# A change to a kernel

A Trainium2 kernel in raw Bass. Each change is traced through the code before it is run; then its result is given, and at the end why.

## The inputs

From the reference program:

~~~python
kernel_name = 'mk_sandwich_d1_jaxref_r4_a225a8'
_drawn_inputs = setup_inputs
def setup_inputs(seed: int=0):
    np.random.seed(seed)
    _w = jnp.asarray
    def _L0_attn_setup():
        import jax, jax.numpy as jnp
        import numpy as np
        import math
        B, N, D, H = (8, 1024, 256, 16)
        DH = D // H
        key = jax.random.key(seed)
        k1, k2, k3, k4 = jax.random.split(key, 4)
        s = 1.0 / math.sqrt(D)
        return {'x': jax.random.normal(k1, (B, N, D), dtype=jnp.float32), 'Wqk': jax.random.normal(k2, (D, D), dtype=jnp.float32) * s, 'Wv': jax.random.normal(k3, (D, D), dtype=jnp.float32) * s, 'Wo': jax.random.normal(k4, (D, D), dtype=jnp.float32) * s, 'tau': jnp.ones((H, 1, 1), dtype=jnp.float32)}
    _L0_attn_in = _L0_attn_setup()
    def _L0_ffn_setup():
        import jax, jax.numpy as jnp
        import numpy as np
        import math
        D_MODEL = 256
        D_FF = 1024
        NUM_EXPERTS = 8
        NUM_SHARED = 1
        E_ROUTED = NUM_EXPERTS - NUM_SHARED
        TOP_K = 2
        CAP_FACTOR = 1.25
        B, S = (4, 512)
        T = B * S
        CAPACITY = math.ceil(CAP_FACTOR * T * TOP_K / E_ROUTED)
        SHARED_SCALE = 1.0
        def _layernorm(x, g, b, eps=1e-05):
            mu = jnp.mean(x, axis=-1, keepdims=True)
            var = jnp.mean((x - mu) ** 2, axis=-1, keepdims=True)
            return (x - mu) * jax.lax.rsqrt(var + eps) * g + b
        key = jax.random.key(seed)
        ks = jax.random.split(key, 10)
        s = 0.02
        return {'x': jax.random.normal(ks[0], (B, S, D_MODEL), dtype=jnp.float32), 'ln_g': jnp.ones((D_MODEL,), jnp.float32), 'ln_b': jnp.zeros((D_MODEL,), jnp.float32), 'Wr': jax.random.normal(ks[1], (D_MODEL, E_ROUTED), jnp.float32) * s, 'W1': jax.random.normal(ks[2], (E_ROUTED, D_MODEL, D_FF), jnp.float32) * s, 'W3': jax.random.normal(ks[3], (E_ROUTED, D_MODEL, D_FF), jnp.float32) * s, 'W2': jax.random.normal(ks[4], (E_ROUTED, D_FF, D_MODEL), jnp.float32) * s, 'W1s': jax.random.normal(ks[5], (D_MODEL, D_FF), jnp.float32) * s, 'W3s': jax.random.normal(ks[6], (D_MODEL, D_FF), jnp.float32) * s, 'W2s': jax.random.normal(ks[7], (D_FF, D_MODEL), jnp.float32) * s}
    _L0_ffn_in = _L0_ffn_setup()
    _d = {'L0_attn_x': _L0_attn_in['x'], 'L0_attn_Wqk': _L0_attn_in['Wqk'], 'L0_attn_Wv': _L0_attn_in['Wv'], 'L0_attn_Wo': _L0_attn_in['Wo'], 'L0_attn_tau': _L0_attn_in['tau'], 'L0_ffn_ln_g': _L0_ffn_in['ln_g'], 'L0_ffn_ln_b': _L0_ffn_in['ln_b'], 'L0_ffn_Wr': _L0_ffn_in['Wr'], 'L0_ffn_W1': _L0_ffn_in['W1'], 'L0_ffn_W3': _L0_ffn_in['W3'], 'L0_ffn_W2': _L0_ffn_in['W2'], 'L0_ffn_W1s': _L0_ffn_in['W1s'], 'L0_ffn_W3s': _L0_ffn_in['W3s'], 'L0_ffn_W2s': _L0_ffn_in['W2s']}
    _x0 = _d['L0_attn_x']
    _d['L0_attn_x'] = jax.random.normal(jax.random.fold_in(jax.random.key(seed), 1), (4, 2048, 256), dtype=_x0.dtype)
    del _x0
    return _d
def setup_inputs(seed=0):
    import zlib
    import numpy as np
    out = dict(_drawn_inputs(seed))
    spreads = {'L0_attn_tau': (1.0, 0.2), 'L0_ffn_ln_g': (1.0, 0.2), 'L0_ffn_ln_b': (0.0, 0.1)}
    factors = {}
    for name, (base, spread) in spreads.items():
        noise = np.random.default_rng([zlib.crc32(name.encode()), seed]).standard_normal(out[name].shape)
        drawn = base * np.exp(spread * noise) if base else spread * noise
        out[name] = jnp.asarray(drawn.astype(out[name].dtype))
    for name, factor in factors.items():
        out[name] = (out[name] * factor).astype(out[name].dtype)
    return out
~~~

## The kernel

This version passes the check below. Parts that the changes do not touch are left out, as marked.

~~~python
from contextlib import ExitStack
import numpy as np
import concourse.bass as bass
from concourse import mybir
ALU = mybir.AluOpType
ACT = mybir.ActivationFunctionType
AX = mybir.AxisListType
F32 = mybir.dt.float32
F32R = mybir.dt.float32r
BF16 = mybir.dt.bfloat16
I32 = mybir.dt.int32
U32 = mybir.dt.uint32
P = 128
EPS = 1e-5
BIG = 3.0e38
OPEN = 4
# ... lines 17 to 20 left out
        self.eng, self.sem, self.base, self.n = eng, sem, base, 0
# ... lines 22 to 29 left out
def sandwich_kernel(nc, x_in, Wqk, Wv, Wo, tau, ln_g, ln_b, Wr, W1, W3, W2, W1s, W3s, W2s, x_turned, out):
    B, N, D = x_in.shape
# ... lines 32 to 34 left out
    KC = D // P
    HB = P // DH
    F = W1s.shape[1]
# ... lines 38 to 40 left out
    GT = 4
    GW = GT * P
    NT = T // P
    NG = T // GW
    GB = N // GW
    TB = N // P
    ST = -(-CAP // P)
# ... lines 48 to 62 left out
    x_t = by_row(x_in.rearrange("b n d -> (b n) d"))
# ... lines 64 to 73 left out
    with ExitStack() as ctx:
        def sb(name, shape, dt=F32):
            return ctx.enter_context(nc.sbuf_tensor("sb_" + name, shape, dt))
        def sem(name):
            return ctx.enter_context(nc.semaphore(name))
        bank = [ctx.enter_context(nc.psum_tensor(f"bank{i}", [P, 512], F32)) for i in range(8)]
        ident = sb("ident", [P, P])
        onesb = sb("onesb", [P, P], BF16)
# ... lines 82 to 84 left out
        slot = sb("slot", [P, ST])
# ... lines 86 to 92 left out
        mhalf = sb("mhalf", [P, GT])
# ... lines 94 to 96 left out
        wvT, wo = wvo[:, 0, :, :], wvo[:, 1, :, :]
        wr = sb("wr", [P, KC, QUAD])
        gcol = sb("gcol", [P, KC])
        bcol = sb("bcol", [P, KC])
        taus = sb("taus", [P, KC])
        wup_hi = [sb(f"wup_hi{s}", [P, 2, KC, F], F32R) for s in range(2)]
        wup_lo = [sb(f"wup_lo{s}", [P, 2, KC, F], F32R) for s in range(2)]
# ... lines 104 to 109 left out
        xin = sb("xin", [P, 2, GT, D])
        xn = sb("xn", [P, GT, D])
        ln_o = sb("ln_o", [P, GT, D])
        xnorm = [xn, ln_o]
        x2 = sb("x2", [P, 2, GT, D])
# ... lines 115 to 122 left out
        ysb = sb("ysb", [P, 2, GT, D])
        hfull = sb("hfull", [P, KC, GW])
        h_hi = sb("h_hi", [P, 2, KC, GW], F32R)
        h_lo = sb("h_lo", [P, 2, KC, GW], F32R)
# ... lines 127 to 131 left out
        stage_first = [rowsf[:, 0:GT * D], rowsf[:, GT * D:2 * GT * D], flat4(ysb[:, 0, :, :])]
        stage_later = [flat4(xin[:, 0, :, :]), flat4(xin[:, 1, :, :]), flat4(xn[:, :, :])]
        turned_at = lambda b, q: ((hfull[:, :, :], act[:, 0:KC, :])[q] if b == 0 and q < 2 else
# ... lines 135 to 140 stand in the diff
                  by_tile(early[:, 0:GT * D]), wvo[:, :, :, :].rearrange("p a k d -> p (a k) d"),
                  x2[:, 0, :, :], x2[:, 1, :, :], ln_o[:, :, :], by_tile(own[:, 0:GT * D]),
                  by_tile(rowsf[:, 0:GT * D]), ysb[:, 1, :, :],
                  hfull[:, :, :].rearrange("p k (t d) -> p (k t) d", d=D)]
        close_x = by_tile(rowsf[:, GT * D:2 * GT * D])
        st = sb("st", [P, GT, 6])
# ... lines 147 to 153 stand in the diff
        mvB = sb("mvB", [P, GT, 2])
        rstdB = sb("rstdB", [P, GT])
# ... lines 156 to 163 left out
        gf, tsb = by_tile(own[:, 0:KC * D]), by_tile(own[:, KC * D:2 * KC * D])
# ... lines 165 to 208 left out
        wv_in = sem("wv_in")
        const_in = sem("const_in")
        vec_in = sem("vec_in")
        tau_in = sem("tau_in")
        const_ok = sem("const_ok")
        tau_ok = sem("tau_ok")
        wvT_ps = sem("wvT_ps")
        wvT_ok = sem("wvT_ok")
        x_in_s = [sem(f"x_in{i}") for i in range(2)]
        a_chain = sem("a_chain")
        a_var = sem("a_var")
# ... lines 220 to 225 stand in the diff
        xthi_ok = sem("xthi_ok")
        xtlo_ok = sem("xtlo_ok")
# ... lines 228 to 237 left out
        first_hi = sem("first_hi")
        first_lo = sem("first_lo")
# ... lines 240 to 245 left out
        xres_in = [sem(f"xres_in{i}") for i in range(2)]
# ... lines 247 to 252 left out
        ut_ps = sem("ut_ps")
        hT_ok = sem("hT_ok")
# ... lines 255 to 272 left out
        w_lo = sem("w_lo")
# ... lines 274 to 280 left out
        hhi_ok = sem("hhi_ok")
        hlo_ok = sem("hlo_ok")
        a_ps = sem("a_ps")
        b_ps = sem("b_ps")
# ... lines 285 to 325 left out
        def shared_chunk(b, j, wide=False):
            c = Chunk(b * GB + j, (j + HELD) % 2, 0, [P] * GT, b * H_LOADS + 16 * j, PIECES, wide=wide)
            c.stored = b * (8 * GB) + 16 * (j // 2)
            return c
# ... lines 330 to 365 left out
        CLOSE = NG - 1
# ... lines 367 to 370 left out
        BEFORE = 56
        END = 2 * FM * FIRST
        schedule = [[] for _ in range(BEFORE + END)]
        def put(b, origin, q, names):
            for name, at in names:
                schedule[BEFORE + origin + at].append((name, b, q))
        X_STEPS = (("x_stats", 0), ("x_norm", 3), ("x_high", 4), ("x_part", 5), ("x_gram", 7))
        T_STEPS = (("x_turned", (13, 16, 18, 20)), ("x_keep", (16, 18, 21, 23)), ("x_low", (17, 19, 22, 24)))
# ... lines 379 to 385 stand in the diff
                       (0, 1, 2, 2, 3, 3, 4, 5, 6, 6, 7, 8, 9, 9, 10, 10, 11))
        O_STEPS = (("o_mix", 0), ("o_stats", 1), ("o_norm", 3), ("o_apply", 3), ("o_add", 5), ("u_stats", 7),
                   ("u_norm", 9), ("u_turn0", 11), ("u_turn1", 12), ("u_route", 14), ("u_copy", 15))
        O_NAMES = [name for name, _ in O_STEPS]
        R_NAMES = ("r_top", "r_next", "u_count", "u_slot", "u_place")
        def put_routing(b, origin, pairs, firsts, apart):
            for pair in range(2):
                put(b, origin, pair, zip(R_NAMES, pairs[pair]))
            for q in range(GB):
                put(b, origin, q, [(f"u_send{t}", firsts[q] + apart * t) for t in range(GT)])
        for name, places in X_FIRST_AT:
# ... lines 397 to 406 stand in the diff
        put(0, -BEFORE, 0, [("blank_row", 24)])
        put(0, -BEFORE, 0, [("silu_ready", 38)])
        for q, places in enumerate(((-14, -13, -12, -12, -11, -10, -8, -7, -6, 1, 2),
# ... lines 410 to 435 left out
        def opens(b, q):
            return b == 0 and q == 0
        def attend(steps, place):
            for name, b, q in schedule[BEFORE + place]:
                if name in steps:
                    steps[name](b, q)
# ... lines 442 to 449 stand in the diff
                sp.sem_inc(opened, OPEN)
            def load_piece(w, j, up, dn, stage):
                if not (isinstance(w, int) and w == 0 and j < 3):
                    sp.wait_ge(w_lo, w * PIECES + (j - 2))
                    sp.sem_inc(sp_go, 1)
                if j < 4:
                    src = up[j // 2][(j % 2) * P:(j % 2 + 1) * P, :]
                    dst = stage[j % 3]
                else:
                    src = dn[j - 4]
                    dst = stage[j % 3]
                sp.dma_start(dst, src).then_inc(stage_in[j % 3], 16)
            def load_x(b, q):
                sp.dma_start(xin[:, q % 2, :, :], x_t[b * GB + q]).then_inc(x_in_s[q % 2], 16)
            def load_turned(b, q):
                if b == 0 and q < 2:
                    return
                if b > 0 and q > 1:
                    sp.wait_ge(xtlo_ok, b * GB + (q - 1))
                    sp.sem_inc(sp_go, 1)
                sp.wait_ge(xn_ok, OPEN + b * GB + (q % 2 + 3))
                sp.sem_inc(sp_go, 1)
                sp.dma_start(turned_at(b, q).rearrange("p k n -> p (k n)"), x_turned[b * GB + q]).then_inc(xT_in[q], 16)
            def first_x(b, q):
                for k in range(2):
                    sp.wait_ge(xtlo_ok, b * GB - 1 + k)
                    sp.sem_inc(sp_go, 1)
# ... lines 477 to 499 left out
            def store_h(b, q):
                if q > 0:
                    sp.wait_ge(hT_ok, OPEN + b * (2 * GB) + (2 * q + 2))
                    sp.sem_inc(sp_go, 1)
# ... lines 504 to 506 left out
            def w_next(b, j):
                if j == 0:
                    for done, count in ((xn_ok, OPEN + NG), (xlo_ok, OPEN + NG - GB), (xtlo_ok, NG)):
                        sp.wait_ge(done, count)
                        sp.sem_inc(sp_go, 1)
# ... lines 512 to 514 left out
            steps = {"x_turned": load_turned, "x_first": first_x, "x_norm": next_x, "m_dots": first_res, "u_stats": store_x2, "u_turn0": next_res,
                     "u_turn1": store_h, "blank_row": blank_row, "w_load": w_load, "w_next": w_next}
            def load_h(b, j):
                n = b * GB + j
                sp.wait_ge(h_out, OPEN + b * H_LOADS + 16 * j)
                sp.sem_inc(sp_go, 1)
                sp.wait_ge(hlo_ok, n)
                sp.sem_inc(sp_go, 1)
                if j == 1:
                    sp.wait_ge(lg_ps, OPEN + b * GB + 1)
                    sp.sem_inc(sp_go, 1)
                sp.dma_start(flat_h(hfull), hT_d[n]).then_inc(h_in, 16)
            def store_y(b, j):
                sp.wait_ge(y_sb, OPEN + b * GB + (j + 1))
                sp.sem_inc(sp_go, 1)
# ... lines 530 to 540 stand in the diff
            w_load(0, 0)
            for q in range(2):
                sp.dma_start(turned_at(0, q).rearrange("p k n -> p (k n)"), x_turned[q]).then_inc(xT_in[q], 16)
            weight(wo, Wo, const_in)
            for j in (1, 2):
                w_load(0, j)
            sp.wait_ge(const_ok, 1)
            sp.dma_start(wr[:, :, 0:E], Wr.rearrange("(k p) n -> p k n", p=P)).then_inc(vec_in, 16)
            with nc.allow_non_contiguous_dma(reason="vectors of 256 values"):
                for dst, src in ((gcol, ln_g), (bcol, ln_b)):
                    sp.dma_start(dst[:, :], src.rearrange("(k p) -> p k", p=P)).then_inc(vec_in, 16)
                for h in range(HB):
                    src = tau.rearrange("(k h) a b -> (a b) h k", h=HB)[:, h, :]
                    sp.dma_start(taus[h * DH:(h + 1) * DH, :], src.broadcast_to([DH, KC])).then_inc(tau_in, 16)
            sp.wait_ge(const_ok, NCONST)
# ... lines 556 to 609 left out
        def _(pool):
# ... lines 611 to 650 left out
            made(v.affine_select(out=headmask[:, :, :], in_=headmask[:, :, :], compare_op=ALU.is_ge, fill=0.0,
                                 base=DH - 1, pattern=[[DH, HB], [0, DH]], channel_multiplier=-1))
# ... lines 653 to 659 stand in the diff
            def u_rstd(b, q):
                pool.wait_ge(b_var2, b * GB + (q + 1))
                v.tensor_tensor(rstd2[:, :], ve2[:, :], mhalf[:, :], ALU.pow).then_inc(b_rstd2, 1)
            def u_send(t):
                def step(b, q):
                    if t == 0:
# ... lines 666 to 670 left out
                        pool.sem_inc(pool_go, 1)
# ... lines 672 to 678 left out
            steps = {"x_stats": x_rstd, "o_stats": o_rstd, "u_stats": u_rstd, "zero_row": zero_row,
# ... lines 680 to 758 left out
            def last_sum(g):
                pool.wait_ge(t_act, g + 1)
                pool.sem_inc(pool_go, 1)
                y = last_y[g % TY]
                pool.indirect_dma_start(out_near, bass.IndirectOffsetOnAxis(ap=outidx[:, GROUP[g]:GROUP[g] + 1], axis=0),
                                        flat4(y), None, compute_op=ALU.add).then_inc(t_out[g % TY], 16)
            for g in range(NG):
                pool.wait_ge(t_var, g + 1)
                v.tensor_tensor(t_scale[g % SLOTS], t_ve[g % SLOTS], mhalf[:, :], ALU.pow).then_inc(t_rstd, 1)
                if g == 0:
# ... lines 769 to 771 left out
                    pool.sem_inc(pool_go, 1)
# ... lines 773 to 775 left out
                    for late in range(CLOSE - 3, CLOSE):
                        last_sum(late)
# ... lines 778 to 783 stand in the diff
                s.activation(xx[q % 2][:, :, 0, :], xnorm[q % 2][:, :, :], ACT.Copy).then_inc(xhi_ok, 1)
            def x_keep(b, q):
                cols = slice(q * GW, (q + 1) * GW)
                act_e.wait_ge(xT_in[q], 16 * (b + 1))
                act_e.wait_ge(o_ok, OPEN + (b - 1) * GB + (q + 1))
                s.activation(xT_hi[:, :, cols], turned_at(b, q), ACT.Copy).then_inc(xthi_ok, 1)
            def m_step(dst, src, ready, count, func=ACT.Copy):
                def step(b, q):
                    act_e.wait_ge(ready, b * (MP if ready is m_pe else MD) + count)
                    s.activation(dst, src, func).then_inc(m_act, 1)
                return step
            def m_gram(b, q):
                act_e.wait_ge(g_done, OPEN + b * GB + GB)
                act_e.wait_ge(x2_ok, OPEN + b * GB)
                if b == 0:
                    s.activation(gf[:, 0, :], bank[4][:, 0:D], ACT.Copy).then_inc(m_act, 1)
                    return
                s.activation(gs[:, 0, :], bank[4][:, :], ACT.Copy)
                s.activation(gs[:, 1, P:2 * D], bank[5][:, P:2 * D], ACT.Copy).then_inc(m_act, 1)
            def m_halves(dst, banks, ready, order):
                def step(b, q):
                    for n, k in enumerate(order):
                        act_e.wait_ge(m_pe, b * MP + ready + n)
                        s.activation(dst[:, k, :], bank[banks[k]][:, 0:D], ACT.Copy).then_inc(m_act, 1)
                return step
            def o_apply(b, q):
                act_e.wait_ge(b_nb, b * GB + (q + 1))
                act_e.wait_ge(x2_ok, OPEN + b * GB + q)
                for t in range(GT):
                    ins = s.activation(ln_o[:, t, :], bank[o_bank(b, q) + t // 2][:, (t % 2) * D:(t % 2 + 1) * D],
                                       ACT.Identity, scale=rstdB[:, t:t + 1], bias=nbiasB[:, t:t + 1])
# ... lines 815 to 839 stand in the diff
                     "m_high": m_halves(m_hi, (4, 5), 8, (0, 1)),
                     "o_apply": o_apply, "u_turn0": u_keep(0), "u_turn1": u_keep(1)}
            def prep(c, k):
                if c.expert is not None:
                    act_e.wait_ge(ht_ps, OPEN + c.x * 2 + (k + 1))
                    act_e.wait_ge(hlo_ok, c.n)
                    s.activation(hfull[:, k, 0:c.w], bank[7][:, 0:c.w], ACT.Identity,
                                 scale=gcol[:, k:k + 1], bias=bcol[:, k:k + 1]).then_inc(hf_ok, 1)
                if k == KC - 1:
                    if c.expert is not None:
                        act_e.wait_ge(hf_ok, c.x * 2 + 2)
                    elif c.held or c.n % GB:
                        act_e.wait_ge(h_in, c.landed)
                    else:
                        act_e.wait_ge(hT_ok, OPEN + c.n * 2 + 2)
                    if not (isinstance(c.n, int) and c.n == 0):
                        act_e.wait_ge(b_ps, OPEN + (c.n - 1) * FM)
                    s.activation(chunk_h(h_hi, c), chunk_from(c), ACT.Copy).then_inc(hhi_ok, 1)
            def high_piece(w, j, wset, stage):
# ... lines 859 to 864 left out
                hi, lo, src = piece(j, wset, stage)
# ... lines 866 to 871 left out
            def take_y(c):
# ... lines 873 to 880 left out
                else:
                    act_e.wait_ge(y_out[c.slot], OPEN + 16 * stored(c.slot))
                    act_e.wait_ge(ysb_free[c.slot], c.expert + 1)
# ... lines 884 to 889 left out
            def body(prev, c, nxt, between=lambda place: None):
                for m in range(FM):
                    if m == (1 if hurried(prev, c) else BEHIND) and prev is not None:
                        take_y(prev)
                    act_e.wait_ge(a_ps, c.n * FM + (m + 1))
# ... lines 895 to 902 left out
                    elif prev is not None:
                        high(prev, FM - 1)
                    if m in (4, 5) and nxt is not None:
                        prep(nxt, m - 4)
                    if ending:
# ... lines 908 to 924 stand in the diff
            steps["w_high"] = lambda b, j: high_piece(1, j, 1, stage_later)
            for prev, c, nxt in first_chunks():
                body(prev, c, nxt, lambda place: attend(steps, 2 * FM * c.n + place))
# ... lines 928 to 933 left out
            def last_norm(g, half):
# ... lines 935 to 937 left out
                for t in range(2 * half, 2 * half + 2):
                    ins = s.activation(y[:, t, :], y[:, t, :], ACT.Identity,
                                       scale=t_scale[g % SLOTS][:, t:t + 1], bias=t_bias[g % SLOTS][:, t:t + 1])
# ... lines 941 to 951 left out
            for t in range(GT // 2):
                ins = s.activation(last_y[CLOSE % TY][:, t, :], last_y[CLOSE % TY][:, t, :], ACT.Identity,
                                   scale=t_scale[CLOSE % SLOTS][:, t:t + 1], bias=t_bias[CLOSE % SLOTS][:, t:t + 1])
            ins.then_inc(t_act, 1)
        @block.tensor
        def _(pe):
            t_ = nc.tensor
            def three(o, a_hi, a_lo, b_hi, b_lo, start, stop):
                t_.matmul(o, a_lo, b_hi, start=start, stop=False, skip_group_check=True)
                t_.matmul(o, a_hi, b_lo, start=False, stop=False, skip_group_check=True)
                return t_.matmul(o, a_hi, b_hi, start=False, stop=stop, skip_group_check=True)
            def x_gram(b, q):
                if b > 0:
                    pe.wait_ge(xlo_ok, OPEN + (b - 1) * GB + (q + 1))
# ... lines 966 to 975 stand in the diff
                        else:
                            a, o, c = xx[q % 2][:, t, :, :].rearrange("p h d -> p (h d)"), k * P, 2 * D
                        ins = t_.matmul(bank[4 + k][:, o:c], a[:, k * P:(k + 1) * P], a[:, o:c],
                                        start=(q == 0 and t == 0), stop=(q == GB - 1 and t == GT - 1))
# ... lines 980 to 988 stand in the diff
                                     ident[:, :])
            def m_cross(b, q):
# ... lines 991 to 993 left out
                t_.transpose(bank[6][:, o:o + P], gf[:, 0, P:D], ident[:, :]).then_inc(m_pe, 1)
            def m_times_wqk(b, q):
# ... lines 996 to 1007 left out
            def m_dots(b, q):
                for n, k in enumerate((1, 0)):
                    pe.wait_ge(m_act, OPEN + b * MA + 2 + n)
                    for c in range(KC):
                        ins = t_.matmul(bank[6][:, c * P:(c + 1) * P], wqk[:, k, c * P:(c + 1) * P],
                                        tsb[:, k, c * P:(c + 1) * P], start=(k == 1 and c == 0), stop=(k == 0),
                                        skip_group_check=True)
                ins.then_inc(m_pe, 1)
            def m_rowdiag(b, q):
# ... lines 1017 to 1088 left out
            def u_count(b, pair):
# ... lines 1090 to 1104 left out
                for s in range(2 * GT):
                    rest = GT if s < GT else 0
# ... lines 1107 to 1110 left out
            steps = {"x_gram": x_gram, "m_turn": m_turn, "m_cross": m_cross,
# ... lines 1112 to 1114 left out
            def turn(c, k):
                if k == 0:
                    pe.wait_ge(gathered[c.slot], c.landed)
                if not (isinstance(c.x, int) and c.x == 0 and k == 0):
                    pe.wait_ge(hf_ok, c.x * 2 + k)
                for t, w in enumerate(c.widths):
# ... lines 1121 to 1132 stand in the diff
                for which, freed, full in ((0, silu_ok, a_ps), (1, act_ok, b_ps)):
# ... lines 1134 to 1141 stand in the diff
                                    k == 0, k == KC - 1)
                    ins.then_inc(full, 1)
            def down(c, m):
                pe.wait_ge(alo_ok, OPEN + c.n * FM + (m + 1))
                if m == 0:
                    pe.wait_ge(y_sb, OPEN + c.n)
                    if isinstance(c.n, int) and c.n == 0:
                        pe.wait_ge(lno_ok, OPEN + 2)
                        pe.wait_ge(w_lo, c.opening)
# ... lines 1151 to 1157 left out
            def body(prev, c, nxt, between=lambda place: None):
                first_wide = c.wide and prev is not None and not prev.wide
                for m in range(FM):
# ... lines 1161 to 1166 left out
                    elif hurried(prev, c):
                        if m == 0:
                            for late in range(FM - BEHIND, FM):
                                down(prev, late)
# ... lines 1171 to 1183 stand in the diff
                    for _ in range(n.get((b, q), 0)):
# ... lines 1185 to 1191 stand in the diff
            for place in range(-BEFORE, 0):
                attend(opening_steps, place)
            for prev, c, nxt in first_chunks():
                body(prev, c, nxt, lambda place: attend(steps, 2 * FM * c.n + place))
# ... lines 1196 to 1213 left out
        def _(dve):
            v = nc.vector
            SQ = float(np.sqrt(np.float32(N)))
            def stats(ch, src, st_, mv_, between=lambda t: None):
                for t in range(GT):
                    between(t)
                    ins = v.bn_stats(st_[:, t, :], src(t))
                ch.link(ins)
                dve.sem_inc(dve_go, 1)
                for t in range(GT):
                    ins = v.bn_aggr(mv_[:, t, :], st_[:, t, :])
                ch.link(ins)
# ... lines 1226 to 1238 stand in the diff
                dve.wait_ge(a_rstd, g + 1)
                if g < GB + 2:
                    dve.wait_ge(g_done, OPEN + g - 1)
# ... lines 1242 to 1254 stand in the diff
                v.tensor_tensor(xT_lo[:, :, cols], turned_at(b, q), xT_hi[:, :, cols].bitcast(F32),
                                ALU.subtract).then_inc(xtlo_ok, 1)
# ... lines 1257 to 1259 left out
            def m_sum(b, q):
# ... lines 1261 to 1267 left out
                dve.wait_ge(ut_ps, OPEN + b * (2 * GB))
# ... lines 1269 to 1271 left out
            def m_sym(b, q):
# ... lines 1273 to 1277 left out
                v.tensor_tensor(gflat, gflat, bank[6][:, :], ALU.add).then_inc(m_dve, 1)
# ... lines 1279 to 1322 left out
            def o_stats(b, q):
                ch = Chain(dve, b_chain, (b * GB + q) * 2)
                def half(t):
                    if opens(b, q) and t == 0:
                        dve.wait_ge(o_half, 1)
                    if t == (GT // 2 if opens(b, q) else 0):
                        dve.wait_ge(o_ok, OPEN + b * GB + (q + 1))
# ... lines 1330 to 1352 left out
            def u_stats(b, q):
# ... lines 1354 to 1358 left out
                v.tensor_scalar(ve2[:, :], mv2[:, :, 1], 1.0 + EPS, EPS * EPS, ALU.mult, ALU.add).then_inc(b_var2, 1)
            def u_norm(b, q):
                g = b * GB + q
                dve.wait_ge(b_rstd2, g + 1)
                if not (isinstance(b, int) and b == 0):
                    dve.wait_ge(sent[q], b * SENT)
                    dve.wait_ge(ut_ps, OPEN + g * 2 - 2 * (GB - 1))
                elif q in (1, 2):
                    dve.wait_ge(w_lo, PIECES)
# ... lines 1368 to 1371 left out
                for t in range(GT):
                    ins = v.tensor_scalar(u[q][:, t, 0:D], x2[:, q % 2, t, :], mv2[:, t, 0:1], rstd2[:, t:t + 1],
                                          ALU.subtract, ALU.mult)
                    if opens(b, q) and t % 2:
                        ins.then_inc((u_half, u_ok)[t // 2], 1)
                ins = v.tensor_copy(u[q][:, :, TOK], tokid[:, bass.ds(g * GT, GT)])
                if not opens(b, q):
# ... lines 1379 to 1388 stand in the diff
                dve.wait_ge(lg_ps, OPEN + g + 1)
# ... lines 1390 to 1399 left out
            def r_top(b, pair):
# ... lines 1401 to 1403 left out
                v.scalar_tensor_tensor(out=lg, in0=oh[:, :, 0, :], scalar=-BIG, in1=lg,
                                       op0=ALU.mult, op1=ALU.add).then_inc(r_top_ok, 1)
# ... lines 1406 to 1440 left out
            steps = {"x_stats": x_stats, "x_norm": x_norm, "x_part": x_part, "x_low": x_low, "o_add": o_add,
# ... lines 1442 to 1445 left out
            def low_piece(w, j, wset, stage):
                hi, lo, src = piece(j, wset, stage)
# ... lines 1448 to 1479 left out
            def body(prev, c, nxt, between=lambda place: None):
                for m in range(FM):
# ... lines 1482 to 1484 left out
                    dve.wait_ge(b_ps, OPEN + c.n * FM + (m + 1))
                    v.tensor_tensor(act[:, m % 3, 0:c.w], bank[(4 if c.wide and m % 2 else 0) + 1][:, 0:c.w],
                                    act[:, m % 3, 0:c.w], ALU.mult).then_inc(act_ok, 1)
# ... lines 1488 to 1500 left out
            def scale_taus(b, q):
                dve.wait_ge(const_ok, NCONST)
                dve.wait_ge(tau_in, 16 * HB)
                v.tensor_reduce(own16, ident[:, :].rearrange("p (h e) -> p e h", e=DH), AX.X, ALU.add)
                v.tensor_scalar(taus[:, :], taus[:, :], 1.0 / SQ, None, ALU.mult).then_inc(tau_ok, 1)
                dve.wait_ge(tau_ok, 1)
# ... lines 1507 to 1514 stand in the diff
            steps["h_first"] = h_first
            steps["w_first_low"] = lambda b, j: low_piece(0, j, 0, stage_first)
            for place in range(-BEFORE, 0):
                attend(steps, place)
            def indices(b, q):
# ... lines 1520 to 1533 left out
                dve.sem_inc(r_idx, 1)
# ... lines 1535 to 1546 left out
            def last_half(g, h):
                dve.wait_ge((dn_half, dn_done)[h], (1, OPEN + NCH * FM)[h])
                half = flat4(last_y[g % TY][:, 2 * h:2 * h + 2, :])
# ... lines 1550 to 1601 left out
            for h in (1, 0):
                dve.wait_ge((t_act, t_sum)[h], (NG, HELD + 2)[h])
                half = slice(2 * h, 2 * h + 2)
# ... lines 1605 to 1608 left out
def kernel(**inputs):
# ... lines 1610 to 1625 left out
    turned = x.reshape(b * n // 512, 128, 4, d // 128, 128).transpose(0, 4, 3, 2, 1)
    turned = _np.ascontiguousarray(turned).reshape(b * n // 512, 128, d * 4)
# ... lines 1628 to 1634 left out
~~~

## The check

Each version is built for the chip and then run in the instruction-level simulator with its race detector on. The run must end, and the outputs must be finite and agree with the reference within bounds. A version can fail by a data race, a semaphore race, a deadlock, NaN or inf, wrong values, a read of memory that it has not written, or a refusal by the build. The simulator fills memory that was never written with NaN and refuses most reads of bytes that still belong to an earlier tile.

## Change 1, to the kernel above

~~~diff
--- before.py
+++ after.py
@@ -135,6 +135,7 @@
                                   xin[:, q % 2, :, :].rearrange("p t d -> p (t d)").rearrange("p (k n) -> p k n", k=KC))
         nothing = sb("nothing", [P, 1])
         center = ysb[:, 1, 0:KC, :]
+        wv = ysb[:, 1, KC:2 * KC, :]
         TY = 13
         SLOTS = 5
         last_y = [xin[:, 0, :, :], xin[:, 1, :, :], xn[:, :, :], hr[:, :, :].rearrange("p k (t d) -> p (k t) d", d=D),
@@ -147,7 +148,8 @@
         mv = sb("mv", [P, GT, 2])
         stX = sb("stX", [P, 2, GT, 6])
         mvX = sb("mvX", [P, 2, GT, 2])
-        rstdX = sb("rstdX", [P, 2, GT])
+        rstdX = sb("rstdX", [P, GB, GT])
+        nbX = sb("nbX", [P, 2, GT])
         veX = sb("veX", [P, GB, GT])
         outidx = sb("outidx", [P, NG], U32)
         stB = sb("stB", [P, GT, 6])
@@ -220,6 +222,10 @@
         a_rstd = sem("a_rstd")
         xn_ok = sem("xn_ok")
         xn_tile = sem("xn_tile")
+        xn_third = sem("xn_third")
+        x_early = sem("x_early")
+        x_nb = sem("x_nb")
+        first_full = sem("first_full")
         xhi_ok = sem("xhi_ok")
         xlo_ok = sem("xlo_ok")
         xT_in = [sem(f"xT_in{i}") for i in range(GB)]
@@ -379,7 +385,7 @@
         M_STEPS = ("m_gram", "m_turn", "m_cross", "m_sym", "m_times_wqk", "m_keep_t", "m_dots", "m_pick", "m_rowdiag",
                    "m_logits", "m_exp", "m_softmax", "m_times_wo", "m_keep_n", "m_times_wv", "m_high", "m_low")
         X_FIRST_AT = (("x_stats", (8, 9, 11, 13)), ("x_norm", (10, 12, 14, 15)), ("x_gram", (10, 12, 14, 15)),
-                      ("x_turned", (14, 14, 14, 15)), ("x_keep", (16, 18, 24, 26)), ("x_low", (19, 20, 34, 34)))
+                      ("x_turned", (14, 14, 14, 15)), ("x_keep", (13, 18, 27, 29)), ("x_low", (17, 24, 35, BEFORE + 2)))
         M_FIRST_AT = (20, 22, 22, 23, 24, 25, 26, 28, 30, 31, 32, 33, 34, 35, 36, 36, 37)
         M_AT_PLACES = (None, (0, 1, 2, 2, 3, 3, 4, 5, 6, 6, 7, 8, 9, 9, 10, 10, 11),
                        (0, 1, 2, 2, 3, 3, 4, 5, 6, 6, 9, 10, 11, 11, 12, 12, 13),
@@ -397,10 +403,12 @@
             for q, at in enumerate(places):
                 put(0, -BEFORE, q, [(name, at)])
         put(0, -BEFORE, 0, zip(M_STEPS, M_FIRST_AT))
-        put(0, -BEFORE, 0, [("scale_taus", 25)])
-        for j, at in enumerate((17, 19, 19, 29, 33, 34)):
+        put(0, -BEFORE, 0, [("scale_taus", 23), ("wv_keep", 33)])
+        put(0, -BEFORE, 0, [("wv_turn", 27)])
+        put(0, -BEFORE, 1, [("wv_turn", 31)])
+        for j, at in enumerate((17, 21, 26, 28, 37, 37)):
             put(0, -BEFORE, j, [("w_first", at)])
-        for j, at in enumerate((19, 24, 24, 34, 38, 38)):
+        for j, at in enumerate((19, 24, 34, 44, 45, 47)):
             put(0, -BEFORE, j, [("w_first_low", at)])
         for j, at in ((3, 21), (4, 22), (5, 23)):
             put(0, -BEFORE, j, [("w_load", at)])
@@ -442,8 +450,9 @@
         block = ctx.enter_context(nc.Block())
         @block.sync
         def _(sp):
-            for k in range(2):
-                sp.dma_start(x2[:, k, :, :], x_t[k]).then_inc(xres_in[k], 16)
+            for landed, tiles in ((x_early, slice(0, GT // 2)), (xres_in[0], slice(GT // 2, GT))):
+                sp.dma_start(x2[:, 0, tiles, :], x_t[0][:, tiles, :]).then_inc(landed, 16)
+            sp.dma_start(x2[:, 1, :, :], x_t[1]).then_inc(xres_in[1], 16)
             for opened in (hT_ok, g_done, o_ok, m_act, lno_ok, x2_ok, *x2_out, u_ok, ut_ps, lg_ps,
                            lg_ok, r_slot, r_read, xhi_ok, xlo_ok, xn_ok, b_ps, ht_ps, h_out, act_ok, silu_ok, alo_ok, dn_done,
                            y_sb, *y_out):
@@ -530,11 +539,10 @@
                 k = (j + HELD) % 2
                 sp.dma_start(y_t[b * GB + j], ysb[:, k, :, :]).then_inc(y_out[k], 16)
             def weight(dst, src, done):
-                sp.dma_start(dst if dst is tsb else dst[:, :, :],
-                             src.rearrange("(k p) n -> p k n", p=P)).then_inc(done, 16)
+                sp.dma_start(dst[:, :, :], src.rearrange("(k p) n -> p k n", p=P)).then_inc(done, 16)
             for k in range(2):
                 sp.sem_inc(x_in_s[k], 16)
-            weight(tsb, Wv, wv_in)
+            weight(wv, Wv, wv_in)
             for k in range(2):
                 sp.dma_start(xin[:, k, :, :], x_t[2 + k]).then_inc(x_in_s[k], 16)
             weight(wqk, Wqk, const_in)
@@ -653,7 +661,7 @@
             assert n_const[0] == NCONST
             def x_rstd(b, q):
                 pool.wait_ge(a_var, b * GB + (q + 1))
-                v.tensor_tensor(rstdX[:, q % 2, :], veX[:, q, :], mhalf[:, :], ALU.pow).then_inc(a_rstd, 1)
+                v.tensor_tensor(rstdX[:, q, :], veX[:, q, :], mhalf[:, :], ALU.pow).then_inc(a_rstd, 1)
             def o_rstd(b, q):
                 pool.wait_ge(b_var, b * GB + (q + 1))
                 v.tensor_tensor(rstdB[:, :], veB[:, :], mhalf[:, :], ALU.pow).then_inc(b_rstd, 1)
@@ -778,6 +786,14 @@
         @block.scalar
         def _(act_e):
             s = nc.scalar
+            def x_norm(b, q):
+                if b > 0:
+                    return
+                act_e.wait_ge(x_nb, q + 1)
+                x = x2[:, q, :, :] if q < 2 else xin[:, q % 2, :, :]
+                for t, done in ((2, xn_third), (3, xn_ok)):
+                    s.activation(xnorm[q % 2][:, t, :], x[:, t, :], ACT.Identity, scale=rstdX[:, q, t:t + 1],
+                                 bias=nbX[:, q % 2, t:t + 1]).then_inc(done, 1)
             def x_high(b, q):
                 act_e.wait_ge(xn_ok, OPEN + b * GB + (q + 1))
                 act_e.wait_ge(g_done, OPEN + b * GB + q - 1)
@@ -815,25 +831,32 @@
                     if opens(b, q) and t == 1:
                         ins.then_inc(lno_half, 1)
                 ins.then_inc(lno_ok, 1)
+            def first_keep(k):
+                act_e.wait_ge(ut_ps, OPEN + k + 1)
+                act_e.wait_ge(vec_in, 48)
+                s.activation(h_hi[:, shared_chunk(0, 0).slot, k, :], bank[6 + k][:, :], ACT.Identity,
+                             scale=gcol[:, k:k + 1], bias=bcol[:, k:k + 1]).then_inc((first_hi, hhi_ok)[k], 1)
+                if k == 1:
+                    s.activation(hfull[:, 1, :], bank[7][:, :], ACT.Identity,
+                                 scale=gcol[:, 1:2], bias=bcol[:, 1:2]).then_inc(hT_ok, 1)
             def u_keep(k):
                 def step(b, q):
-                    if opens(b, q) and k == 1:
+                    if opens(b, q):
+                        first_keep(k)
                         return
                     act_e.wait_ge(ut_ps, OPEN + b * (2 * GB) + (2 * q + k + 1))
                     act_e.wait_ge(lg_ps, OPEN + b * GB + q)
-                    if b == 0 and q == 0:
-                        act_e.wait_ge(vec_in, 48)
                     if q == 0:
                         act_e.wait_ge(hlo_ok, b * GB)
                     else:
                         act_e.wait_ge(h_out, OPEN + b * H_LOADS + 16 * (q - 1))
-                    if opens(b, q):
-                        s.activation(h_hi[:, shared_chunk(0, 0).slot, 0, :], bank[6][:, :], ACT.Identity,
-                                     scale=gcol[:, 0:1], bias=bcol[:, 0:1]).then_inc(first_hi, 1)
                     s.activation((hfull if q == 0 else hr)[:, k, :], bank[6 + k][:, :], ACT.Identity,
                                  scale=gcol[:, k:k + 1], bias=bcol[:, k:k + 1]).then_inc(hT_ok, 1)
                 return step
-            steps = {"x_high": x_high, "x_keep": x_keep, "m_gram": m_gram,
+            def wv_keep(b, q):
+                act_e.wait_ge(wvT_ps, KC)
+                s.activation(wvT[:, :, :].rearrange("p k d -> p (k d)"), bank[1][:, :], ACT.Copy).then_inc(wvT_ok, 1)
+            steps = {"x_norm": x_norm, "wv_keep": wv_keep, "x_high": x_high, "x_keep": x_keep, "m_gram": m_gram,
                      "m_keep_t": m_halves(tsb, (5, 4), 2, (1, 0)),
                      "m_exp": m_step(lc[:, :, :], lc[:, :, :], m_dve, 3, ACT.Exp),
                      "m_keep_n": m_halves(tsb, (6, 5), 6, (0, 1)),
@@ -908,17 +931,10 @@
                         between(2 * m)
                         high(c, m)
                     between(2 * m + 1)
-            act_e.wait_ge(wvT_ps, 1)
-            s.activation(wvT[:, :, :].rearrange("p k d -> p (k d)"), bank[6][:, :], ACT.Copy).then_inc(wvT_ok, 1)
             steps["w_first"] = lambda b, j: high_piece(0, j, 0, stage_first)
-            def h_first(b, q):
-                slot = shared_chunk(0, 0).slot
-                act_e.wait_ge(hT_ok, OPEN + 2)
-                s.activation(h_hi[:, slot, 1, :], hfull[:, 1, :], ACT.Copy).then_inc(hhi_ok, 1)
             def silu_ready(b, q):
                 act_e.wait_ge(const_ok, NCONST)
                 s.activation(nothing[:, :], mhalf[:, 0:1], ACT.Silu)
-            steps["h_first"] = h_first
             steps["silu_ready"] = silu_ready
             for place in range(-BEFORE, 0):
                 attend(steps, place)
@@ -966,10 +982,10 @@
                 if q == 0:
                     pe.wait_ge(lno_ok, OPEN + b * GB)
                 for t in range(GT):
-                    if b == 0 and t < GT - 1:
-                        pe.wait_ge(xn_tile, q * (GT - 1) + t + 1)
+                    if b == 0 and t < GT // 2:
+                        pe.wait_ge(xn_tile, q * (GT // 2) + t + 1)
                     elif b == 0:
-                        pe.wait_ge(xn_ok, OPEN + (q + 1))
+                        pe.wait_ge((xn_third, xn_ok)[t - 2], (0, OPEN)[t - 2] + (q + 1))
                     for k in range(KC):
                         if b == 0:
                             a, o, c = xnorm[q % 2][:, t, :], k * P, D
@@ -980,9 +996,7 @@
                 ins.then_inc(g_done, 1)
             def m_turn(b, q):
                 pe.wait_ge(m_act, OPEN + b * MA + 1)
-                if b == 0:
-                    pe.wait_ge(wvT_ok, 1)
-                else:
+                if b > 0:
                     pe.wait_ge(r_read, OPEN + b * 2)
                     for k, c in ((0, 0), (0, 1), (1, 1)):
                         t_.transpose(bank[6][:, k * D + c * P:k * D + (c + 1) * P], gs[:, c, D + k * P:D + (k + 1) * P],
@@ -1121,12 +1135,27 @@
                     ins = t_.transpose(bank[7][:, t * P:t * P + w], rows[0:w, c.slot, t, k * P:(k + 1) * P],
                                        ident[0:w, 0:w])
                 ins.then_inc(ht_ps, 1)
+            def first_up(c):
+                pe.wait_ge(first_hi, 1)
+                pe.wait_ge(w_lo, 4)
+                for k, turned in ((0, first_hi), (1, hhi_ok)):
+                    pe.wait_ge(turned, 1)
+                    for which in range(2):
+                        for w in (wup_lo, wup_hi):
+                            t_.matmul(bank[which][:, :], w[c.wset][:, which, k, 0:P], h_hi[:, c.slot, k, :],
+                                      start=(k == 0 and w is wup_lo), stop=False, skip_group_check=True)
+                for k, rest in ((0, first_lo), (1, hlo_ok)):
+                    pe.wait_ge(rest, 1)
+                    for which, full in ((0, a_ps), (1, b_ps)):
+                        ins = t_.matmul(bank[which][:, :], wup_hi[c.wset][:, which, k, 0:P], h_lo[:, c.slot, k, :],
+                                        start=False, stop=(k == KC - 1), skip_group_check=True)
+                        if k == KC - 1:
+                            ins.then_inc(full, 1)
             def up(c, m, first_wide):
-                opening = isinstance(c.n, int) and c.n == 0 and m == 0
-                if opening:
-                    pe.wait_ge(first_lo, 1)
-                    pe.wait_ge(w_lo, 4)
-                elif m == 0:
+                if isinstance(c.n, int) and c.n == 0 and m == 0:
+                    first_up(c)
+                    return
+                if m == 0:
                     pe.wait_ge(hlo_ok, c.n + 1)
                     pe.wait_ge(w_lo, c.opening)
                 back = 1 if c.wide and not (first_wide and m == 0) else 0
@@ -1134,8 +1163,6 @@
                     o = bank[(4 if c.wide and m % 2 else 0) + which][:, 0:c.w]
                     pe.wait_ge(freed, OPEN + c.n * FM + (m - back))
                     for k in range(KC):
-                        if opening and k == 1:
-                            pe.wait_ge(hlo_ok, 1)
                         wh = wup_hi[c.wset][:, which, k, m * P:(m + 1) * P]
                         wl = wup_lo[c.wset][:, which, k, m * P:(m + 1) * P]
                         ins = three(o, wh, wl, h_hi[:, c.slot, k, 0:c.w], h_lo[:, c.slot, k, 0:c.w],
@@ -1171,13 +1198,19 @@
                     elif prev is not None:
                         down(prev, m + FM - BEHIND)
                     between(2 * m + 1)
+            ONES_MADE = 4
+            pe.wait_ge(const_ok, ONES_MADE)
+            for _ in range(75):
+                t_.matmul(bank[0][:, 0:P], onesb[:, :], onesb[:, :], start=True, stop=True)
             pe.wait_ge(const_ok, NCONST)
-            pe.wait_ge(wv_in, 16)
-            for k in range(KC):
+            def wv_turn(b, k):
+                if k == 0:
+                    pe.wait_ge(wv_in, 16)
                 for c in range(KC):
-                    ins = t_.matmul(bank[6][:, k * D:(k + 1) * D], tsb[:, c, k * P:(k + 1) * P], center[:, c, :],
+                    ins = t_.matmul(bank[1][:, k * D:(k + 1) * D], wv[:, c, k * P:(k + 1) * P], center[:, c, :],
                                     start=(c == 0), stop=(c == KC - 1))
-            ins.then_inc(wvT_ps, 1)
+                ins.then_inc(wvT_ps, 1)
+            steps["wv_turn"] = wv_turn
             def keep_clock(step, n):
                 def paced(b, q):
                     step(b, q)
@@ -1185,7 +1218,7 @@
                         t_.matmul(bank[0][:, 0:P], onesb[:, :], onesb[:, :], start=True, stop=True)
                 return paced
             opening_steps = dict(steps)
-            for name, n in (("m_times_wqk", {(0, 0): 3}), ("m_dots", {(0, 0): 18}), ("m_rowdiag", {(0, 0): 40}),
+            for name, n in (("m_times_wqk", {(0, 0): 3}), ("wv_turn", {(0, 1): 12}),
                             ("m_times_wo", {(0, 0): 3}), ("m_times_wv", {(0, 0): 6}), ("o_mix", {(0, 1): 25, (0, 2): 35}),
                             ("u_turn1", {(0, 0): 36})):
                 opening_steps[name] = keep_clock(steps[name], n)
@@ -1226,13 +1259,18 @@
             def x_from(b, q):
                 return x2[:, q, :, :] if b == 0 and q < 2 else xin[:, q % 2, :, :]
             def x_stats(b, q):
-                if b == 0 and q < 2:
-                    dve.wait_ge(xres_in[q], 16)
+                if b == 0 and q == 0:
+                    dve.wait_ge(x_early, 16)
+                elif b == 0 and q == 1:
+                    dve.wait_ge(xres_in[1], 16)
                 else:
                     dve.wait_ge(x_in_s[q % 2], b * (8 * GB) + 16 * (q // 2 + 1))
                 ch = Chain(dve, a_chain, (b * GB + q) * 2)
                 x = x_from(b, q)
-                stats(ch, lambda t: x[:, t, :], stX[:, q % 2, :, :], mvX[:, q % 2, :, :])
+                def half(t):
+                    if b == 0 and q == 0 and t == GT // 2:
+                        dve.wait_ge(xres_in[0], 16)
+                stats(ch, lambda t: x[:, t, :], stX[:, q % 2, :, :], mvX[:, q % 2, :, :], half)
                 v.tensor_scalar(veX[:, q, :], mvX[:, q % 2, :, 1], EPS, None, ALU.add).then_inc(a_var, 1)
             def x_norm(b, q):
                 g = b * GB + q
@@ -1242,13 +1280,17 @@
                 else:
                     dve.wait_ge(xhi_ok, OPEN + g - GB - 1)
                     dve.wait_ge(xlo_ok, OPEN + g - GB - 1)
-                for t in range(GT):
+                for t in range(GT if b > 0 else GT // 2):
                     ins = v.tensor_scalar(xnorm[q % 2][:, t, :], x_from(b, q)[:, t, :], mvX[:, q % 2, t, 0:1],
-                                          rstdX[:, q % 2, t:t + 1],
+                                          rstdX[:, q, t:t + 1],
                                           ALU.subtract, ALU.mult)
-                    if b == 0 and t < GT - 1:
+                    if b == 0:
                         ins.then_inc(xn_tile, 1)
-                ins.then_inc(xn_ok, 1)
+                if b == 0:
+                    v.scalar_tensor_tensor(out=nbX[:, q % 2, :], in0=mvX[:, q % 2, :, 0], scalar=-1.0,
+                                           in1=rstdX[:, q, :], op0=ALU.mult, op1=ALU.mult).then_inc(x_nb, 1)
+                else:
+                    ins.then_inc(xn_ok, 1)
             def x_low(b, q):
                 cols = slice(q * GW, (q + 1) * GW)
                 dve.wait_ge(xthi_ok, b * GB + (q + 1))
@@ -1379,10 +1421,12 @@
                     ins.then_inc(u_ok, 1)
             def first_keep(b, q):
                 if opens(b, q):
-                    dve.wait_ge(ut_ps, OPEN + 2)
+                    dve.wait_ge(first_hi, 1)
                     dve.wait_ge(vec_in, 48)
-                    v.tensor_scalar(hfull[:, 1, :], bank[7][:, :], gcol[:, 1:2], bcol[:, 1:2],
-                                    ALU.mult, ALU.add).then_inc(hT_ok, 1)
+                    v.tensor_scalar(hfull[:, 0, :], bank[6][:, :], gcol[:, 0:1], bcol[:, 0:1],
+                                    ALU.mult, ALU.add).then_inc(first_full, 1)
+                    dve.wait_ge(first_full, 1)
+                    dve.sem_inc(hT_ok, 1)
             R_STEPS, S_STEPS = 9, 8
             def u_copy(b, q):
                 g = b * GB + q
@@ -1507,8 +1551,9 @@
             steps["scale_taus"] = scale_taus
             def h_first(b, q):
                 slot = shared_chunk(0, 0).slot
-                dve.wait_ge(hT_ok, OPEN + 2)
                 for k, (ready, done) in enumerate(((first_hi, first_lo), (hhi_ok, hlo_ok))):
+                    if k == 1:
+                        dve.wait_ge(hT_ok, OPEN + 2)
                     dve.wait_ge(ready, 1)
                     v.tensor_tensor(h_lo[:, slot, k, :], hfull[:, k, :], h_hi[:, slot, k, :].bitcast(F32),
                                     ALU.subtract).then_inc(done, 1)
~~~

### Trace

1. The hunks in order:
- New view `wv = ysb[:, 1, KC:2*KC, :]`. `rstdX` becomes `[P, GB, GT]`; `nbX` is new.
- New semaphores `xn_third`, `x_early`, `x_nb`, `first_full`.
- Places move for `x_keep`, `x_low` (q=3 at `BEFORE + 2`), `scale_taus`, `w_first`, `w_first_low`. `wv_turn` and `wv_keep` are placed.
- SP: the first x load is split; Wv lands in `wv`, not `tsb`.
- Pool: `rstdX[:, q, :]`.
- ACT: `x_norm` for tiles 2 and 3; `first_keep`; `wv_keep` from bank 1; `h_first` removed.
- PE: `x_gram` waits, `m_turn` without `wvT_ok`, `first_up`, 75 warm matmuls on bank 0, `wv_turn` in bank 1.
- DVE: split stats wait, half of `x_norm` plus `nbX`, `first_keep` on `hfull[:, 0]`, `h_first` wait moved.

2. Split load. Tiles 0 and 1 raise `x_early` to 16, tiles 2 and 3 raise `xres_in[0]` to 16. DVE waits `x_early` before t=0, and `half(2)` waits `xres_in[0]` before t=2. Each DMA has its own semaphore, so each 16 means its whole half has landed, as the Trainium skill's DMA page requires. ACT reads x only after `x_nb`, which DVE raises later. Closed.

3. Normalisation, b=0. DVE writes tiles 0 and 1, raising `xn_tile` by two per q, then `nbX = -mean*rstd` raises `x_nb`. ACT waits `x_nb >= q+1` and computes x*rstd + nb. PE waits at q=0: `xn_tile` 1, 2, `xn_third` 1, `xn_ok` OPEN+1. At q=3: 7, 8, 4, OPEN+4. Totals are 8, 8, 4, OPEN+4, so they agree.

4. Can a slot be rewritten under ACT? At q=2 DVE waits `g_done >= OPEN+1`, meaning gram 0 is done, which waited ACT's tile 3. That covers both `xnorm[0]` and `nbX[:, 0]`. At q=3 gram 1 does the same. `mvX` is not read by ACT. `x_stats` q=2 (place 11) follows `x_norm` q=0 (place 10) on DVE. Pool's write for q=2 has no wait on ACT's q=0 read, but `rstdX` now has a row per q, so there is no overlap. In b=1, DVE is past the whole opening attention before it raises `a_var`.

5. Is xin overwritten while ACT reads it? `load_turned` q=2 waits `xn_ok >= OPEN+3`, ACT's tile 3 of q=2. ACT is strict FIFO in the Trainium skill's PSUM page, and ACT had waited `x_nb`, so DVE's reads are finished too. For q=3 the wait is OPEN+4. Closed.

6. Wv. The DMA writes ysb tiles 2 and 3 of slot 1; `center` holds tiles 0 and 1; `stage_first[2]` is slot 0. They are disjoint. PE `wv_turn(0,0)` waits `wv_in` 16, and the constants are covered by the `NCONST` wait before all steps. Each k raises `wvT_ps`, so it ends at 2 = KC, which `wv_keep` waits. The step is in `steps` before `opening_steps = dict(steps)`. The second start in bank 1 clears bits but not data, and nothing more accumulates in columns 0..255.

7. Who orders `wvT` before `m_times_wv` (place 36), now that `m_turn` no longer waits `wvT_ok`? ACT's `wv_keep` is at 33 and `m_keep_n` at 35, so any wait on `m_act` from `m_keep_n` covers it; the lines of `m_times_wv` are left out, but its operand is `m_keep_n`'s `tsb`. The old `m_turn` wait also guarded bank 6, which Wv no longer uses. Bank 1 is next written in `first_up` after `first_hi`, a later ACT instruction than `wv_keep`. Closed for the printed users.

8. Weight pieces. SP loads pieces 3, 4, 5 after `w_lo` 1, 2, 3, that is, DVE places 19, 24, 34. ACT highs: 17, 21, 26, 28, 37, 37. Is there a cycle? Piece 2 low (34) needs ACT 26. ACT 37 needs SP's piece 5, which needs DVE 34. ACT before 37 needs PE and DVE steps placed no later than 36. SP, stalled on piece 5 until DVE 34, delays only its later items. Lows 3, 4, 5 at 44, 45, 47 precede `u_norm` of q=0 at 48, hence the `w_lo >= PIECES` wait of q=1. No cycle is found.

9. `x_low` q=3 at index 58 is place 2 of the first chunk, and the DVE `steps` still hold it there. Its source `turned_at(0,3)` is `xin[:, 1]`. `first_x` for b=1 waits `xtlo_ok` 3, then 4; `w_next` waits NG. The source is kept. Would PE's `o_mix` q=3 wait for it before issuing the matmuls that DVE needs to reach place 2? The q=3 places and that wait are left out. `keep_clock` lists only (0,1) and (0,2), which suggests q=3 lies in the body. A residual doubt remains.

10. Bank sharing in `first_keep`. ACT reads bank 6 into `h_hi` k=0 and raises `first_hi`. DVE waits `first_hi` before it reads bank 6. ACT meanwhile reads bank 7 twice, on one engine. The Trainium skill's PSUM page makes even two reads of one bank collide, and this wait keeps them apart.

11. `hT_ok` gets one increment from ACT (k=1) and one from DVE (after `first_full`). Could ACT's q=1 increment stand in for DVE's at a wait for OPEN+2? `u_keep` for q=1 waits `lg_ps >= OPEN+1`, the logits of q=0, which use both halves of `hfull`; DVE's increment comes before those. DVE `h_first` k=0 reads its own `hfull[:, 0]` after the `first_full` wait, and k=1 waits OPEN+2 and `hhi_ok`. A PE wait freeing bank 6 for q=1 is left out, but q=0's route is at place 1 and `first_up` waits `hlo_ok` 1 at the start of the body.

12. `first_up`. For each bank: k=0 lo*h_hi (start), hi*h_hi, the same for k=1, then hi*h_lo for k=0 and k=1 (stop). These are the six products of two `three` calls. One start is issued per bank, and `a_ps` and `b_ps` rise once each. `w_lo >= 4` covers the four up pieces; `first_hi`, `hhi_ok`, `first_lo`, `hlo_ok` cover the h halves. Dropping the `silu_ok`/`act_ok` waits is harmless at count OPEN+0. Bank 0 carried only PE clock matmuls among the printed opening writes.

13. Warm-up: `const_ok >= 4` must include `onesb`. The Pool lines are left out. `scale_taus` at 23 follows `m_sym`, still waits for its inputs and comes before `m_pick` at 28. SBUF growth is tens of bytes.

14. No printed line shows a fault. The riskiest new access is DVE's read of bank 6 beside ACT's, closed by `dve.wait_ge(first_hi, 1)`. The remaining doubts are the unseen place of `o_mix` q=3 and the constant 4. The forecast is a pass.

Verdict before the run: it passes the check (chance of passing: 77 in 100).

### Result

The version passed the check. It also gave the right result on a Trainium2 chip.

## Why change 1 passed

A near version failed with a data race:

~~~text
RaceCondition: Single-core race (core 0)
WRITE(sb_rstdX) without proper synchronization with prior op READ(sb_rstdX) which is Activation instruction #1, but this WRITE is only synchronized with Activation instructions through #0.
Prior Instruction I-1788 : ACT Activation wait:S[x_nb]>=1 out=[dt.float32@sb_xn_set+512:[[1024, 128], [1, 256]]] in=[dt.float32@sb_x2_set+512:[[2048, 128], [1, 256]], dt.float32@sb_nbX_set+2:[[8, 128], [1, 1]], dt.float32@sb_rstdX_set+2:[[8, 128], [1, 1]], 0] func=ActivationFunctionType.Identity  update:S[xn_third]++1
[cut]
~~~

From that version to this one (the hunks that bear on the fault; one other is left out):

~~~diff
--- before.py
+++ after.py
@@ -149,5 +149,5 @@
         stX = sb("stX", [P, 2, GT, 6])
         mvX = sb("mvX", [P, 2, GT, 2])
-        rstdX = sb("rstdX", [P, 2, GT])
+        rstdX = sb("rstdX", [P, GB, GT])
         nbX = sb("nbX", [P, 2, GT])
         veX = sb("veX", [P, GB, GT])
@@ -662,5 +662,5 @@
             def x_rstd(b, q):
                 pool.wait_ge(a_var, b * GB + (q + 1))
-                v.tensor_tensor(rstdX[:, q % 2, :], veX[:, q, :], mhalf[:, :], ALU.pow).then_inc(a_rstd, 1)
+                v.tensor_tensor(rstdX[:, q, :], veX[:, q, :], mhalf[:, :], ALU.pow).then_inc(a_rstd, 1)
             def o_rstd(b, q):
                 pool.wait_ge(b_var, b * GB + (q + 1))
@@ -793,5 +793,5 @@
                 x = x2[:, q, :, :] if q < 2 else xin[:, q % 2, :, :]
                 for t, done in ((2, xn_third), (3, xn_ok)):
-                    s.activation(xnorm[q % 2][:, t, :], x[:, t, :], ACT.Identity, scale=rstdX[:, q % 2, t:t + 1],
+                    s.activation(xnorm[q % 2][:, t, :], x[:, t, :], ACT.Identity, scale=rstdX[:, q, t:t + 1],
                                  bias=nbX[:, q % 2, t:t + 1]).then_inc(done, 1)
             def x_high(b, q):
@@ -1283,5 +1283,5 @@
                 for t in range(GT if b > 0 else GT // 2):
                     ins = v.tensor_scalar(xnorm[q % 2][:, t, :], x_from(b, q)[:, t, :], mvX[:, q % 2, t, 0:1],
-                                          rstdX[:, q % 2, t:t + 1],
+                                          rstdX[:, q, t:t + 1],
                                           ALU.subtract, ALU.mult)
                     if b == 0:
@@ -1289,5 +1289,5 @@
                 if b == 0:
                     v.scalar_tensor_tensor(out=nbX[:, q % 2, :], in0=mvX[:, q % 2, :, 0], scalar=-1.0,
-                                           in1=rstdX[:, q % 2, :], op0=ALU.mult, op1=ALU.mult).then_inc(x_nb, 1)
+                                           in1=rstdX[:, q, :], op0=ALU.mult, op1=ALU.mult).then_inc(x_nb, 1)
                 else:
                     ins.then_inc(xn_ok, 1)
~~~

The easiest place to break is Pool's `rstdX` write for q=2. Tiles 2 and 3 are now normalised on ACT, with `scale=rstdX[:, q, t:t + 1]`. Pool's write waits only `a_var`. DVE raises the third `a_var` after its own `x_norm` for q=0 (place 10) and `x_stats` for q=2 (place 11), and neither waits for ACT's q=0 activations. With `[P, 2, GT]` and `q % 2`, q=2 rewrites the row that ACT may still be reading. `rstdX = sb("rstdX", [P, GB, GT])` gives each of the four q its own row.

The near version shows this. Its message names I-1788, an ACT read of `sb_rstdX_set+2` that waits `S[x_nb]>=1`, so q=0, t=2. The printed part of the message does not name the writing instruction. The only printed instruction that writes `rstdX` is Pool's in `x_rstd`, and the next one after q=0 to write that row is q=2's; the write is ordered with ACT only through #0.

In the kernel before the change only DVE read `rstdX` in these lines, and DVE itself raised the later `a_var`, which protected the two rows.

`nbX` and `xnorm` keep two slots safely: DVE's q=2 step waits `g_done >= OPEN + 1`, and that gram waited for ACT's `xn_ok`. The deciding rule comes from the code and the message: an overwrite must be ordered after every reader.

The trace in hindsight. The forecast was right. Step 4 decided it: it saw that Pool's q=2 write has no wait on ACT's q=0 read and closed it by the row per q, which is the near version's fault. 

Step 7 rested on unseen lines of `m_times_wv`, step 11 on unseen logits and bank 6 waits, step 9 on the unseen places of q=3, and step 13 took `ONES_MADE = 4` on trust. The pass settles these for the simulator, and the separate chip run gave the right result. Step 14 ranked the bank 6 read as riskiest; the `rstdX` row deserved that place.

To carry over. When part of a computation moves to another engine, list every small operand it now reads there and check that the next writer of each slot waits for that engine, or that no slot is reused. A wait that protects one two-slot buffer, such as `g_done` for `nbX`, does not protect another buffer written by a different engine, unless that engine waits for a signal raised after that wait.
